# A change to a kernel

A Trainium2 kernel in raw Bass. Each change is traced through the code before it is run; then its result is given, and at the end why.

## The inputs

From the reference program:

~~~python
kernel_name = 'mk_gnn_resnorm_d2_gnn_r16_3ba587'
~~~

The reference program's inputs, by name, type and shape:

~~~text
x: float32 [625, 512]
src: int32 [20625]
dst: int32 [20625]
edge_type_2: int32 [20625]
L0_gnn_W: float32 [512, 512]
L0_gnn_b: float32 [512]
L0_gnn_gamma: float32 [512]
L0_gnn_beta: float32 [512]
L1_gnn_basis1: float32 [30, 512, 512]
L1_gnn_att1: float32 [2, 30]
L1_gnn_gate_w1: float32 [2, 512, 1]
L1_gnn_root1: float32 [512, 512]
L1_gnn_bias1: float32 [512]
L1_gnn_basis2: float32 [30, 512, 512]
L1_gnn_att2: float32 [2, 30]
L1_gnn_gate_w2: float32 [2, 512, 1]
L1_gnn_root2: float32 [512, 512]
L1_gnn_bias2: float32 [512]
~~~

## The kernel

This version passes the check below. Parts that the changes do not touch are left out, as marked.

~~~python
from contextlib import ExitStack
import numpy as np
import concourse.bass as bass
from concourse import mybir
F32 = mybir.dt.float32
F32R = mybir.dt.float32r
F16 = mybir.dt.float16
BF16 = mybir.dt.bfloat16
U16 = mybir.dt.uint16
I32 = mybir.dt.int32
ALU = mybir.AluOpType
ACT = mybir.ActivationFunctionType
AX = mybir.AxisListType
P = 128
N = 625
D = 512
E = 20625
NB = 30
R = 2
PC = 125
NC = N // PC
KC = D // P
N2 = N + 1
HALF = ((0, 320), (320, N2 - 320))
T = -(-E // P)
G = 6
NG = T // G
W = 32
WIN = R * W
BW = N - 1 + W
ROWS = T // 2
MAXW = -(-N // W)
V_GATE, V_BIAS1, V_B, V_GAMMA, V_BETA, NV = 0, 2 * R, 2 * R + 1, 2 * R + 2, 2 * R + 3, 2 * R + 4
assert T == NG * G and T == 2 * ROWS and G % 2 == 0
KB = 4
PB = NB * KB
CH = 8
SUB = 4
RING = 4
OH = 12
GA = 4
KEYS = NC * WIN
WBLK = 6
EPS = 1e-5
def gnn_block(nc, x, src, dst, etype, W0, b0, gamma, beta,
              basis1, att1, gate1, root1, bias1, basis2, att2, gate2, root2, bias2, out):
    ctx = ExitStack()
    def sem(name):
        return ctx.enter_context(nc.semaphore(name))
    def sb(name, shape, dt, scope=ctx):
        return scope.enter_context(nc.sbuf_tensor(name, shape, dt))
    def share(*phases):
        def length(tensors):
            return sum(int(np.prod(shape[1:])) * (2 if dt in (F16, BF16, U16) else 4) for _, shape, dt in tensors)
        made = {}
        for i, tensors in enumerate(phases):
            scope = ctx if i == len(phases) - 1 else ExitStack()
            for name, shape, dt in tensors:
                made[name] = sb(name, shape, dt, scope)
            if scope is ctx:
                rest = max(map(length, phases)) - length(tensors)
                if rest:
                    sb(f"after_{name}", [P, -(-rest // 4)], F32)
            else:
                scope.close()
        return made
    with ctx:
        reg_r = share([("basis_ring", [P, RING, SUB, D], F32)], [("res", [PC, NC, D], F32)])
        ring, res = reg_r["basis_ring"], reg_r["res"]
        stage = sb("w_stage", [P, 2, 2, D], F32R)
        w_old = share([("oh_key", [P, OH, KEYS], F16), ("oh_diff", [P, 3, GA * P], F16),
                       ("oh_src", [P, 3, G * P], F16)],
# ... lines 73 to 79 left out
        reg_x = share([("B", [PC, NC, R, BW], U16), ("edgeT", [P, 3, T], F32), ("key", [P, T], F32),
                       ("key2", [P, T], F32), ("base_b", [P, NG], F32), ("beyond", [P, T], F32),
                       ("vec_rows_q", [NV, D], F32)],
                      [("hlT", [P, 2, KC, N2], F32R)])
# ... lines 84 to 98 left out
        w0T_full, w0T_lo, w0T_hi, hf, r1T, root2_raw, root2_lo, root2_hi = (
            reg_q[n] for n in ("w0T_full", "w0T_lo", "w0T_hi", "hf", "r1T", "root2_raw", "root2_lo", "root2_hi"))
# ... lines 101 to 110 left out
        mm = sb("mm", [ROWS, 2], F32)
        gmm = sb("gmm", [1, 4, NG], F32)
        base_i = sb("base_i", [1, NG], I32)
        spans = sb("spans", [1, MAXW], F32)
        more_f = sb("more_f", [1, 1], F32)
# ... lines 116 to 118 left out
        S = sb("S", [PB, 2, SUB, 32], F32)
# ... lines 120 to 133 left out
        psM = ctx.enter_context(nc.psum_tensor("psM", [P, 4, 512], F32))
        psE = ctx.enter_context(nc.psum_tensor("psE", [P, 2, 512], F32))
        psW = ctx.enter_context(nc.psum_tensor("psW", [P, 2, 512], F32))
# ... lines 137 to 142 left out
        basis_used = sem("basis_used")
        w_hi, w_lo = sem("w_hi"), sem("w_lo")
        w_moved = [sem(f"w_moved{i}") for i in range(2)]
        consts = sem("consts")
        round_step, gen_ready, gen_used, gen_added = (
            sem("round_step"), sem("gen_ready"), sem("gen_used"), sem("gen_added"))
        pchain = sem("pchain")
        ident_in = sem("ident_in")
        main_full = sem("main_full")
        free_act, free_dve = sem("free_act"), sem("free_dve")
        vchain = sem("vchain")
        achain = sem("achain")
# ... lines 155 to 158 left out
        diff_ready, src_ready = sem("diff_ready"), sem("src_ready")
        key_ready, adj_used = sem("key_ready"), sem("adj_used")
        win_added = sem("win_added")
        in_lo, in_hi = sem("in_lo"), sem("in_hi")
# ... lines 163 to 178 left out
        x_pe = {}
        uses, releaser = {}, []
        def use(name, by):
            uses[name] = len(releaser)
            releaser.append(by)
        for a in range(3):
            use(("edge", a), "dve")
# ... lines 186 to 196 left out
        for h in range(2):
            use(("dinv", h), "dve")
        NBB = -(-NC * R * NC // 4)
        BB_STEPS = [[]] + [[b for b in (2 * i, 2 * i + 1) if b < NBB] for i in range(2 * KC - 1)]
        assert sum(map(len, BB_STEPS)) == NBB
        for f in range(KC):
            for h in range(2):
                use(("agg0", f, h), "dve")
                for b in BB_STEPS[2 * f + h]:
                    use(("bb", b), "act")
        for c in range(NC):
            use(("g", c), "dve")
        EARLY = -(-HALF[0][1] // PC)
        for c in range(EARLY):
            use(("x1T", c), "dve")
        for h in range(2):
            for f in range(KC):
                use(("root1", f, h), "act")
                if h == 0 and EARLY + f < NC:
                    use(("x1T", EARLY + f), "dve")
        for L in range(2):
            for h in range(2):
                use(("gate_rows", L, h), "act")
            for c in range(NC):
                for r in range(R):
                    use(("Z", L, c, r), "dve")
                    if (c, r) == (0, 0):
                        use(("gate", L), "act")
            if L == 0:
                for h in range(2):
                    for f in range(KC):
                        use(("h", f, h), "dve")
        for c in range(NC):
            use(("out", c), "dve")
        def bank(name):
            return psM[:, uses[name] % 4, :]
        def wait_full(eng, name):
            eng.wait_ge(main_full, uses[name] + 1)
        def release(ins, name, by):
            assert releaser[uses[name]] == by
            ins.then_inc(free_act if by == "act" else free_dve, 1)
        def wait_free(pe, name):
            before = uses[name] - 4
            if before >= 0:
                by = releaser[before]
                pe.wait_ge(free_act if by == "act" else free_dve, releaser[:before + 1].count(by))
        def natural(ap):
            return ap.rearrange("p (k c u) -> p c u k", k=KB, c=KC)
        def in_q(ap):
            return ap.rearrange("p (c u k) -> p c u k", k=KB, c=KC)
        def q_as_natural(ap):
            return ap.rearrange("p (c u k) -> p k c u", k=KB, c=KC)
        def w_block(L, kc):
            b = L * KC + kc
            return w03[:, b % WBLK] if b % WBLK < 4 else w45[:, b % WBLK - 4]
        FIRST_XW = 3
        TURN_FIRST = 3
        TURN_AT = dict(zip((0, 1, 4, 8, 12, 16), range(TURN_FIRST, len(turned))))
        LOW_BEFORE = {2: [0], 3: [1], 4: [2], 5: [3], 6: [4]}
        for g, i in TURN_AT.items():
            if i > KC:
                LOW_BEFORE.setdefault(g + 2 + (i == KC + 1), []).append(i)
        LEAD = 2
        LATE_MOVES = 2 * (WBLK - KC) + CH
        MOVE_AFTER = 9
        def edge_rows(eng, a, v):
            whole = E // (2 * P)
            eng.dma_start(rows_i[0:whole, a], v[0:whole * 2 * P].rearrange("(t h e) -> t h e", h=2, e=P)) \
                .then_inc(edges_in, 16)
            eng.dma_start(rows_i[whole:ROWS, a].rearrange("t h e -> t (h e)")[:, 0:E - whole * 2 * P],
                          v[whole * 2 * P:E].rearrange("(t e) -> t e", t=1)).then_inc(edges_in, 16)
        block = ctx.enter_context(nc.Block())
        @block.sync
        def _(sp):
            sp.wait_ge(rows_set, 3)
            edge_rows(sp, 1, dst)
            for L, a in enumerate((att1, att2)):
                for r in range(R):
                    sp.dma_start(attp[:, L, r], a[r].unsqueeze(1).broadcast_to([NB, KB]),
                                 allow_slow_non_contiguous=True).then_inc(att_in, 16)
            def load(n):
                L, c, g = n // (CH * SUB), n // SUB % CH, n % SUB
                if n >= RING:
                    sp.wait_ge(basis_used, n - RING + 1)
                rows = (basis1, basis2)[L].rearrange("b (k c j g) o -> (b k) c g j o", k=KB, c=CH, j=4, g=SUB)
                sp.dma_start(ring[0:PB, n % RING], rows[:, c, g]).then_inc(basis_in[n % RING], 16)
            def move(cc):
                L, c = cc // CH, cc % CH
                sp.wait_ge(w_lo, cc + 1)
                if L * KC + c // 2 >= WBLK:
                    sp.wait_ge(main_full, uses[("Z", 0, NC - 1, R - 1)] + 1)
                elif L * KC + c // 2 >= 4:
                    sp.wait_ge(adj_used, T)
                for r in range(R):
                    for j in range(4):
                        sp.dma_start(w_block(L, c // 2)[64 * (c % 2) + 16 * j:64 * (c % 2) + 16 * j + 16, r]
                                     .bitcast(F32),
                                     stage[32 * j + 16 * r:32 * j + 16 * r + 16, cc % 2].bitcast(F32)
                                     ).then_inc(w_moved[cc % 2], 16)
            for n in range(2 * CH * SUB):
                load(n)
                if n == RING - 1:
                    for row, vec in ((V_GATE, gate1[:, :, 0]), (V_GATE + R, gate2[:, :, 0]), (V_BIAS1, bias1.unsqueeze(0)),
                                     (V_B, b0.unsqueeze(0)), (V_GAMMA, gamma.unsqueeze(0)), (V_BETA, beta.unsqueeze(0))):
                        sp.dma_start(vec_rows[row:row + vec.shape[0], :], vec).then_inc(vec_in, 16)
                cc, late = divmod(n - MOVE_AFTER, SUB)
                if 0 <= cc < LATE_MOVES and late == 0:
                    move(cc)
                if n == 2 * CH * SUB - 3:
                    move(LATE_MOVES)
                    move(LATE_MOVES + 1)
            for cc in range(LATE_MOVES + 2, 2 * CH):
                move(cc)
            for c in range(NC):
                sp.wait_ge(o_ready, c + 1)
                sp.dma_start(out.rearrange("(c p) o -> p c o", p=PC)[:, c], xs[:, c]).then_inc(out_done, 16)
            sp.wait_ge(out_done, 16 * NC)
        @block.gpsimd
        def _(pool):
            chained = [0]
            def link(ins):
                chained[0] += 1
                ins.then_inc(pchain, 1)
                pool.wait_ge(pchain, chained[0])
            at = E % P
            for a, value in enumerate((-1, N - 1, 0)):
                nc.gpsimd.memset(rows_i[64:ROWS, a, 1, at:], value).then_inc(rows_set, 1)
            pool.wait_ge(rows_set, 3)
            link(nc.gpsimd.memset(ident[:], 0.0))
            nc.gpsimd.affine_select(out=ident[:], in_=ident[:], compare_op=ALU.not_equal, fill=1.0, base=0,
                                    pattern=[[-1, P]], channel_multiplier=1).then_inc(consts, 1)
            nc.gpsimd.iota(iota_f[:], pattern=[[1, 640]], base=0, channel_multiplier=0,
                           allow_small_or_imprecise_dtypes=True).then_inc(consts, 1)
            nc.gpsimd.memset(mhalf[:], -0.5).then_inc(consts, 1)
            nc.gpsimd.memset(ones_f[:], 1.0).then_inc(consts, 1)
            nc.gpsimd.memset(BB[:, NC * R * N:].bitcast(F32), 0.0).then_inc(consts, 1)
            nc.gpsimd.memset(B[:], 0).then_inc(consts, 1)
            def diff(g):
                if g >= 3:
                    pool.wait_ge(src_ready, g - 2)
                nc.gpsimd.tensor_tensor(
                    oh_diff[:, g % 3, :].rearrange("p (t w) -> p t w", t=GA),
                    iota_f[:, 0:P].unsqueeze(1).broadcast_to([P, GA, P]),
                    edgeT[:, 0, g * G:g * G + GA].unsqueeze(2).broadcast_to([P, GA, P]),
                    ALU.subtract).then_inc(diff_ready, 1)
            pool.wait_ge(consts, 6)
            pool.wait_ge(place_ready, 1)
            diff(0)
            diff(1)
            for g in range(2, NG):
                for i in LOW_BEFORE.get(g, ()):
                    what, c = turned[i]
                    pool.wait_ge(in_hi, i + 1)
                    n = slice(c * PC, (c + 1) * PC)
                    lo, full, hi = (xT_lo[:, :, n], xT_full[:, :, n], xT_hi[:, :, n]) if what == "xT" else \
                        (w0T_lo[:, c, :], w0T_full[:, c, :], w0T_hi[:, c, :])
                    nc.gpsimd.tensor_tensor(lo, full, hi.bitcast(F32), ALU.subtract).then_inc(in_lo, 1)
                diff(g)
                if g == NG // 2:
                    pool.wait_ge(vec_in, 16 * 6)
                    nc.gpsimd.tensor_copy(in_q(vec_rows_q[:]), natural(vec_rows[:])).then_inc(vec_permuted, 1)
            def inverse_root(t, width, by=rstd_ready):
                nc.gpsimd.tensor_tensor(t, t, mhalf[0:t.shape[0], 0:width], ALU.pow).then_inc(by, 1)
            pool.wait_ge(deg_ready, 1)
            nc.gpsimd.tensor_tensor(dinv_p[:], deg[:], mhalf[0:PC, 0:NC], ALU.pow).then_inc(dinv_ready, 1)
# ... lines 362 to 383 left out
        def _(pe):
            last = [None]
            def mm3(o, l_hi, l_lo, r_hi, r_lo, start, stop):
                nc.tensor.matmul(o, l_hi, r_hi, start=start, stop=False)
                nc.tensor.matmul(o, l_hi, r_lo, start=False, stop=False)
                last[0] = nc.tensor.matmul(o, l_lo, r_hi, start=False, stop=stop)
            def done():
                last[0].then_inc(main_full, 1)
            def basis_part(n):
                cc, g = n // SUB, n % SUB
                if n == 0:
                    pe.wait_ge(ident_in, 2)
                if g == 0 and cc >= 2:
                    pe.wait_ge(w_lo, cc - 1)
                pe.wait_ge(basis_in[n % RING], 16 * (n // RING + 1))
                for j in range(4):
                    m = nc.tensor.matmul(psW[32 * j:32 * j + 32, cc % 2, :], S[:, cc // CH, g, :],
                                         ring[0:PB, n % RING, j, :], start=(g == 0), stop=(g == SUB - 1))
                m.then_inc(basis_used, 1)
            parts_done = [0]
            def basis_upto(n):
                for i in range(parts_done[0], n + 1):
                    basis_part(i)
                parts_done[0] = n + 1
# ... lines 408 to 421 left out
            wait_free(pe, "base")
            last[0] = nc.tensor.matmul(bank("base")[:, 0:NG], ones_f[0:1, :], gmm[0:1, 0, :], start=True, stop=True)
            done()
            def turn(i):
                what, c = turned[i]
                pe.wait_ge(x_in if what == "xT" else w0_in, 16)
                wait_free(pe, (what, c))
                for k in range(KC):
                    if what == "xT":
                        last[0] = nc.tensor.transpose(bank(("xT", c))[:, k * PC:(k + 1) * PC],
                                                      xs[:, c, k * P:(k + 1) * P], ident[0:PC, 0:PC])
                    else:
                        last[0] = nc.tensor.transpose(bank(("w0T", c))[:, k * P:(k + 1) * P],
                                                      w0_raw[:, k, c * P:(c + 1) * P], ident[:])
                done()
            def xw_part(i):
                c, k = i // KC, i % KC
                n = slice(c * PC, (c + 1) * PC)
                pe.wait_ge(in_lo, 2 + k if c == 0 else 1 + KC + c)
                if k == 0:
                    wait_free(pe, ("xw", c))
                mm3(bank(("xw", c))[0:PC, :], xT_hi[:, k, n], xT_lo[:, k, n], w0T_hi[:, k], w0T_lo[:, k],
                    k == 0, k == KC - 1)
                if k == KC - 1:
                    done()
            for i in range(TURN_FIRST):
                turn(i)
            basis_upto(LEAD - 1)
            for g in range(NG):
                if g in TURN_AT:
                    turn(TURN_AT[g])
                pe.wait_ge(src_ready, g + 1)
                if g >= 2:
                    pe.wait_ge(win_added, g - 1)
                for j in range(G):
                    t = g * G + j
                    pe.wait_ge(key_ready, t + 1)
                    nc.tensor.matmul(psE[0:PC, g % 2, 0:KEYS], oh_src[:, g % 3, j * P:j * P + PC],
                                     oh_key[:, t % OH, :], start=(j == 0), stop=(j == G - 1)).then_inc(adj_used, 1)
                if FIRST_XW <= g < FIRST_XW + NC * KC:
                    xw_part(g - FIRST_XW)
# ... lines 463 to 479 left out
            for s in range(NC):
                pe.wait_ge(at_ready, s + 1)
                for c in range(NC):
                    last[0] = nc.tensor.matmul(bank("deg")[0:PC, 2 * c:2 * c + 2], AT[:, s, c * PC:(c + 1) * PC],
                                               ones_r[:, 0:2], start=(s == 0 and c == 0),
                                               stop=(s == NC - 1 and c == NC - 1), skip_group_check=True)
            done()
            basis_upto(24)
# ... lines 488 to 495 left out
            for f in range(KC):
                for h, (a, n) in enumerate(HALF):
                    wait_free(pe, ("agg0", f, h))
                    for s in range(NC):
                        pe.wait_ge(z_ready, s + 1)
                        for i in range(2):
                            last[0] = nc.tensor.matmul(bank(("agg0", f, h))[:, 0:n], z[:, i, s, f * P:(f + 1) * P],
                                                       AT[:, s, a:a + n], start=(s == 0 and i == 0),
                                                       stop=(s == NC - 1 and i == 1))
                    done()
                    for b in BB_STEPS[2 * f + h]:
# ... lines 507 to 525 left out
            def x1_turned(c):
                pe.wait_ge(x1_ready, c + 1)
                wait_free(pe, ("x1T", c))
                for k in range(KC):
                    last[0] = nc.tensor.transpose(bank(("x1T", c))[:, k * PC:(k + 1) * PC],
                                                  xs[:, c, k * P:(k + 1) * P], ident[0:PC, 0:PC])
                done()
# ... lines 533 to 536 left out
            for h, (a, n) in enumerate(HALF):
                pe.wait_ge(t_ready, (EARLY, NC)[h])
                for f in range(KC):
# ... lines 540 to 543 left out
                    done()
                    if h == 0 and EARLY + f < NC:
                        x1_turned(EARLY + f)
                    basis_upto(39 + KC * h + f)
            def gates_and_z(L):
                if L == 0:
                    pe.wait_ge(gw_ready, 1)
                for h, (a, n) in enumerate(HALF):
# ... lines 552 to 554 left out
                    for k in range(KC):
                        for i in range(2):
                            last[0] = nc.tensor.matmul(bank(("gate_rows", L, h))[0:2 * R, 0:n],
                                                       gw_hl[:, L, k].rearrange("p i r -> p (i r)"),
                                                       hlT[:, i, k, a:a + n], start=(k + i == 0),
                                                       stop=(k == KC - 1 and i == 1))
                    done()
                for b in range(2):
                    pe.wait_ge(w_moved[b], 128 * (CH // 2) * (L + 1))
                for c in range(NC):
                    n = slice(c * PC, (c + 1) * PC)
                    for r in range(R):
                        wait_free(pe, ("Z", L, c, r))
                        for k in range(KC):
                            w = w_block(L, k)
                            mm3(bank(("Z", L, c, r))[0:PC, :], hlT[:, 0, k, n], hlT[:, 1, k, n], w[:, r, 0], w[:, r, 1],
                                k == 0, k == KC - 1)
# ... lines 572 to 583 left out
            for h, (a, n) in enumerate(HALF):
                for f in range(KC):
                    wait_free(pe, ("h", f, h))
                    for d in range(NC):
                        if f == 0 and h == 0:
                            pe.wait_ge(zg_ready, R * (d + 1))
                        for r in range(R):
                            at = (d * R + r) * N + a
                            for i in range(2):
                                last[0] = nc.tensor.matmul(bank(("h", f, h))[:, 0:n], zg[:, i, d, r, f * P:(f + 1) * P],
                                                           BB[:, at:at + n], start=(d + r + i == 0),
                                                           stop=(d == NC - 1 and r + i == 2))
                    done()
                    basis_upto(min(58 + KC * h + f, 2 * CH * SUB - 1))
            gates_and_z(1)
            for c in range(NC):
# ... lines 600 to 606 left out
                for d in range(NC):
                    if c == 0:
                        pe.wait_ge(zg_ready, R * NC + R * (d + 1))
                    for r in range(R):
                        at = (d * R + r) * N + c * PC
                        for i in range(2):
                            last[0] = nc.tensor.matmul(bank(("out", c))[0:PC, :], BB[:, at:at + PC], zg[:, i, d, r, :],
                                                       start=False, stop=(d == NC - 1 and r + i == 2))
                done()
        @block.scalar
        def _(act):
            act.wait_ge(rows_set, 3)
            edge_rows(act, 0, src)
            edge_rows(act, 2, etype)
            act.dma_start(xs[:], x.rearrange("(c p) o -> p c o", p=PC)).then_inc(x_in, 16)
            act.dma_start(w0_raw[:], W0.rearrange("(c p) o -> p c o", p=P)).then_inc(w0_in, 16)
            chained = [0]
            def link(ins):
                chained[0] += 1
                ins.then_inc(achain, 1)
                act.wait_ge(achain, chained[0])
            def w_part(cc):
                act.wait_ge(basis_used, SUB * (cc + 1))
                if cc >= 2:
                    act.wait_ge(w_moved[cc % 2], 128 * (cc // 2))
                hi, full = stage[:, cc % 2, 0, :], psW[:, cc % 2, :]
                if cc < CH:
                    hi, full = in_q(hi), natural(full)
                nc.scalar.activation(hi, full, ACT.Copy).then_inc(w_hi, 1)
            def places(g):
                act.wait_ge(diff_ready, g + 1)
                link(nc.scalar.activation(oh_diff[:, g % 3, :], oh_diff[:, g % 3, :], ACT.Abs))
                if g >= 3:
                    act.wait_ge(adj_used, G * (g - 2))
                nc.scalar.activation(oh_src[:, g % 3, 0:GA * P], oh_diff[:, g % 3, :], ACT.Relu,
                                     bias=ones_f[:, 0:1], scale=-1.0).then_inc(src_ready, 1)
            def parts(full, hi, ps, name):
                wait_full(act, name)
                nc.scalar.activation(hi, ps, ACT.Copy).then_inc(achain, 1)
                chained[0] += 1
                ins = nc.scalar.activation(full, ps, ACT.Copy)
                ins.then_inc(achain, 1)
                chained[0] += 1
                act.wait_ge(achain, chained[0])
                act.sem_inc(free_act, 1)
                act.sem_inc(in_hi, 1)
            act.wait_ge(consts, 4)
            def turned_parts(i):
                what, c = turned[i]
                n = slice(c * PC, (c + 1) * PC)
                if what == "xT":
                    parts(xT_full[:, :, n], xT_hi[:, :, n],
                          bank(("xT", c))[:, 0:KC * PC].rearrange("p (k n) -> p k n", k=KC), ("xT", c))
                else:
                    parts(w0T_full[:, c, :], w0T_hi[:, c, :], bank(("w0T", c)), ("w0T", c))
            for i in range(TURN_FIRST):
                turned_parts(i)
                if i < 2:
                    places(i)
            for g in range(NG):
                if g >= 2:
                    places(g)
                if g >= FIRST_XW + KC + 1 and (g - FIRST_XW - KC - 1) % KC == 0:
                    c = (g - FIRST_XW - KC - 1) // KC
                    wait_full(act, ("xw", c))
                    release(nc.scalar.activation(xw[:, c, :], bank(("xw", c))[0:PC, :], ACT.Copy), ("xw", c), "act")
                if g in TURN_AT:
                    turned_parts(TURN_AT[g])
                if g % 5 == 0 and g:
                    w_part(g // 5 - 1)
            wait_full(act, "vec")
            link(nc.scalar.activation(vecT[:].rearrange("p i k v -> p (i k v)"), bank("vec")[:, 0:2 * KC * NV], ACT.Copy))
            act.sem_inc(free_act, 1)
            act.sem_inc(vec_ready, 1)
            w_part(5)
            act.wait_ge(free_act, releaser[:uses[("xw", NC - 1)] + 1].count("act"))
            act.wait_ge(dinv_ready, 1)
            for c in range(NC):
                nc.scalar.activation(z[:, 0, c, :], xw[:, c, :], ACT.Copy, scale=dinv_p[:, c:c + 1]).then_inc(z_hi, 1)
            act.wait_ge(z_ready, NC)
            for f in range(KC + 1):
                for b in [b for step in BB_STEPS[2 * f:2 * f + 2] for b in step]:
                    n = min(4, NC * R * NC - 4 * b)
                    wait_full(act, ("bb", b))
                    release(nc.scalar.activation(BB[:, 4 * b * PC:(4 * b + n) * PC].rearrange("p (b n) -> p b n", b=n),
                                                 bank(("bb", b)).bitcast(U16)[0:PC, 0:n * P]
                                                 .rearrange("p (b n) -> p b n", b=n)[:, :, 0:PC], ACT.Copy),
                            ("bb", b), "act")
                if f == 2:
                    w_part(6)
                if f == KC:
                    for kc in range(KC):
                        act.dma_start(root1_raw[:, kc], root1.rearrange("(k c u) o -> c u k o", k=KB, c=KC)[kc]) \
                            .then_inc(root1_in, 16)
                if f:
                    act.wait_ge(bn_ready, f)
                    nc.scalar.activation(hf[:, f - 1, :], hf[:, f - 1, :], ACT.Gelu, bias=bn[:, 1, f - 1:f],
                                         scale=bn[:, 0, f - 1:f]).then_inc(gelu_done, 1)
            w_part(7)
            def x1_hi(c):
                wait_full(act, ("x1T", c))
                nc.scalar.activation(hlT[:, 0, :, c * PC:(c + 1) * PC],
                                     bank(("x1T", c))[:, 0:KC * PC].rearrange("p (k n) -> p k n", k=KC),
                                     ACT.Copy).then_inc(t_hi, 1)
            for c in range(NC):
                act.wait_ge(rstd_ready, KC + 1 + c)
                nc.scalar.activation(xs[:, c, :], x_sum[:, c, :], ACT.Identity, bias=lnm[:, 1, c:c + 1],
                                     scale=lrs[:, c:c + 1]).then_inc(x1_ready, 1)
                for k in ((), (0,), (1,), (2, 3), ())[c]:
                    act.wait_ge(root1_in, 16 * KC)
                    nc.scalar.activation(in_q(root1_hi[:, k]), natural(root1_raw[:, k]), ACT.Copy).then_inc(root_hi, 1)
            act.wait_ge(free_act, releaser[:uses[("bb", NBB - 1)] + 1].count("act"))
            for c in range(EARLY):
                x1_hi(c)
            w_part(8)
            for h, (a, n) in enumerate(HALF):
                for f in range(KC):
                    wait_full(act, ("root1", f, h))
                    n = min(n, N - a)
                    release(nc.scalar.activation(r1T[:, f, a:a + n], bank(("root1", f, h))[:, 0:n], ACT.Identity,
                                                 bias=vecT[:, 0, f, V_BIAS1:V_BIAS1 + 1]), ("root1", f, h), "act")
                    if h == 0 and EARLY + f < NC:
                        x1_hi(EARLY + f)
                    if (h, f) in ((0, 1), (1, 1)):
                        w_part(9 + h)
            def gates_and_z(L):
# ... lines 733 to 744 left out
                for c in range(NC):
                    for r in range(R):
                        wait_full(act, ("Z", L, c, r))
                        nc.scalar.activation(zg[:, 0, c, r, :], bank(("Z", L, c, r))[0:PC, :], ACT.Copy,
                                             scale=gate[:, L, c, r:r + 1]).then_inc(zg_hi, 1)
                    if L == 0 and c in (0, 2, 4):
                        w_part(11 + c // 2)
                    if L == 1 and c == 1:
                        act.wait_ge(root2_in, 16 * KC)
                        nc.scalar.activation(root2_hi[:], root2_raw[:], ACT.Copy).then_inc(root_hi, 1)
# ... lines 755 to 765 left out
        def _(dve):
            chained = [0]
            def link(ins):
                chained[0] += 1
                ins.then_inc(vchain, 1)
                dve.wait_ge(vchain, chained[0])
# ... lines 772 to 784 left out
            for a in range(3):
                wait_full(dve, ("edge", a))
                to, ps = (ap.rearrange(how, h=2) for ap, how in ((edgeT[:, a, :], "p (t h) -> p h t"),
                                                                 (bank(("edge", a))[:, 0:T], "p (h t) -> p h t")))
                link(v.tensor_copy(to, ps) if a < 2 else
                     v.tensor_scalar(to, ps, 0.0, float(W), ALU.not_equal, ALU.mult))
                dve.sem_inc(free_dve, 1)
            chunk = beyond
            link(v.tensor_scalar(chunk[:], edgeT[:, 0, :], float(PC), None, ALU.is_ge))
            for c in range(2, NC):
                link(v.scalar_tensor_tensor(out=chunk[:], in0=edgeT[:, 0, :], scalar=float(c * PC), in1=chunk[:],
                                            op0=ALU.is_ge, op1=ALU.add))
            link(v.scalar_tensor_tensor(out=edgeT[:, 0, :], in0=chunk[:], scalar=-float(PC), in1=edgeT[:, 0, :],
                                        op0=ALU.mult, op1=ALU.add))
            dve.sem_inc(place_ready, 1)
            link(v.scalar_tensor_tensor(out=edgeT[:, 2, :], in0=chunk[:], scalar=float(WIN), in1=edgeT[:, 2, :],
                                        op0=ALU.mult, op1=ALU.add))
            wait_full(dve, "minmax")
            for i, op in enumerate((ALU.min, ALU.max)):
                last = v.tensor_reduce(gmm[0:1, i, :], bank("minmax")[0:1, i * ROWS:(i + 1) * ROWS]
                                       .rearrange("p (g t) -> p g t", t=G // 2), AX.X, op)
            link(last)
            dve.sem_inc(free_dve, 1)
            dve.sem_inc(base_ready, 1)
            v.tensor_copy(base_i[:], gmm[0:1, 0, :])
            link(v.tensor_tensor(gmm[0:1, 2, :], gmm[0:1, 1, :], gmm[0:1, 0, :], ALU.subtract))
            link(v.tensor_reduce(gmm[0:1, 3, 0:1], gmm[0:1, 2, :], AX.X, ALU.max))
            link(v.tensor_scalar(spans[:], iota_f[0:1, 1:MAXW + 1], float(W), gmm[0:1, 3, 0:1], ALU.mult, ALU.is_le))
            link(v.tensor_reduce(more_f[:], spans[:], AX.X, ALU.add))
            link(v.tensor_copy(more_i[:], more_f[:]))
            wait_full(dve, "base")
            link(v.tensor_copy(base_b[:], bank("base")[:, 0:NG]))
            dve.sem_inc(free_dve, 1)
            link(v.tensor_tensor(key2[:].rearrange("p (g t) -> p g t", t=G),
                                 edgeT[:, 1, :].rearrange("p (g t) -> p g t", t=G),
                                 base_b[:].unsqueeze(2).broadcast_to([P, NG, G]), ALU.subtract))
            link(v.tensor_scalar(key[:], key2[:], float(W), 1000.0, ALU.is_ge, ALU.mult))
            link(v.tensor_tensor(key[:], key[:], key2[:], ALU.add))
            link(v.tensor_tensor(key[:], key[:], edgeT[:, 2, :], ALU.add))
            dve.wait_ge(att_in, 16 * 2 * R)
            link(v.memset(S[:], 0.0))
            for L in range(2):
                for g in range(SUB):
                    for r in range(R):
                        last = v.tensor_scalar(S[:, L, g, 16 * r + 4 * g:16 * r + 4 * g + 4], mask4[:],
                                               attp[:, L, r:r + 1], None, ALU.mult)
            last.then_inc(ident_in, 1)
            def w_part(cc):
                dve.wait_ge(w_hi, cc + 1)
                lo, full, hi = stage[:, cc % 2, 1, :], psW[:, cc % 2, :], stage[:, cc % 2, 0, :].bitcast(F32)
                if cc < CH:
                    lo, full, hi = in_q(lo), natural(full), in_q(hi)
                v.tensor_tensor(lo, full, hi, ALU.subtract).then_inc(w_lo, 1)
            def add_window(g):
                at = nc.values_load(base_i[0:1, g:g + 1], engines=[mybir.EngineType.DVE], min_val=0, max_val=N - 1)
                dve.wait_ge(adj_used, min(T, G * (g + 1)))
                to = B[:, :, :, bass.ds(at, W)]
                link(v.tensor_tensor(to, to, psE[0:PC, g % 2, 0:NC * WIN].rearrange("p (c t w) -> p c t w", c=NC, t=R),
                                     ALU.add))
                dve.sem_inc(win_added, 1)
            for t in range(T):
                if t >= OH:
                    dve.wait_ge(adj_used, t - OH + 1)
                if t % G >= GA:
                    v.tensor_scalar(oh_src[:, t // G % 3, t % G * P:(t % G + 1) * P], iota_f[:, 0:P],
                                    edgeT[:, 0, t:t + 1], None, ALU.is_equal)
                v.tensor_scalar(oh_key[:, t % OH, :], iota_f[:, 0:KEYS], key[:, t:t + 1], None, ALU.is_equal) \
                    .then_inc(key_ready, 1)
                if t % G == G // 2 and t > G:
                    add_window(t // G - 1)
                if t % (5 * G) == 5 * G - 1:
                    w_part(t // (5 * G))
            add_window(NG - 2) if (T - 1) % G < G // 2 else None
            add_window(NG - 1)
            more = nc.values_load(more_i[0:1, 0:1], engines=[mybir.EngineType.DVE], min_val=0, max_val=N // W)
            with dve.If(more > 0):
                ROUND = 8
                v.tensor_copy(tile_f[:].rearrange("p (g t) -> p g t", t=G),
                              gmm[0:1, 0, :].unsqueeze(2).broadcast_to([1, NG, G])).then_inc(round_step, 1)
                dve.wait_ge(round_step, 1)
                with dve.Fori(0, more) as r:
                    steps = (
                        lambda: v.tensor_scalar(key2[:], key2[:], float(W), None, ALU.subtract),
                        lambda: v.tensor_scalar(key[:], key2[:], float(W), 1000.0, ALU.is_ge, ALU.mult),
                        lambda: v.tensor_scalar(beyond[:], key2[:], 0.0, 1000.0, ALU.is_lt, ALU.mult),
                        lambda: v.tensor_tensor(key[:], key[:], beyond[:], ALU.add),
                        lambda: v.tensor_tensor(key[:], key[:], key2[:], ALU.add),
                        lambda: v.tensor_tensor(key[:], key[:], edgeT[:, 2, :], ALU.add),
                        lambda: v.tensor_scalar(tile_f[:], tile_f[:], float(W), float(N - 1), ALU.add, ALU.min),
                        lambda: v.tensor_copy(tile_i[:], tile_f[:]))
                    for i, step in enumerate(steps):
                        if i:
                            dve.wait_ge(round_step, r * ROUND + i + 1)
                        step().then_inc(round_step, 1)
                    with dve.Fori(0, T) as t:
                        dve.wait_ge(round_step, (r + 1) * ROUND + 1)
                        v.tensor_scalar(oh_src[:, 0, 0:P], iota_f[:, 0:P], edgeT[:, 0, bass.ds(t, 1)], None, ALU.is_equal)
                        v.tensor_scalar(oh_key[:, 0, :], iota_f[:, 0:KEYS], key[:, bass.ds(t, 1)], None,
                                        ALU.is_equal).then_inc(gen_ready, 1)
                        at = nc.values_load(tile_i[0:1, bass.ds(t, 1)], engines=[mybir.EngineType.DVE], min_val=0,
                                            max_val=N - 1)
                        to = B[:, :, :, bass.ds(at, W)]
                        dve.wait_ge(gen_used, r * T + t + 1)
                        v.tensor_tensor(to, to, psE[0:PC, 0, 0:NC * WIN]
                                        .rearrange("p (c t w) -> p c t w", c=NC, t=R), ALU.add).then_inc(gen_added, 1)
                        dve.wait_ge(gen_added, r * T + t + 1)
            for c in range(NC):
                link(v.tensor_tensor(AT[:, c], B[:, c, 0, 0:N2], B[:, c, 1, 0:N2], ALU.add))
                d = AT[:, c, c * PC:(c + 1) * PC]
                v.tensor_tensor(d, d.bitcast(F32), ident[0:PC, 0:PC], ALU.add).then_inc(at_ready, 1)
            w_part(5)
            wait_full(dve, "deg")
            link(v.tensor_copy(deg[:], bank("deg")[0:PC, 0:2 * NC:2]))
            dve.sem_inc(free_dve, 1)
            dve.sem_inc(deg_ready, 1)
            dve.wait_ge(dinv_ready, 1)
            for c in range(NC):
                last = v.tensor_scalar(diag[:, c, :], ident[0:PC, 0:PC], dinv_p[:, c:c + 1], None, ALU.mult)
            last.then_inc(diag_ready, 1)
            for c in range(NC):
                dve.wait_ge(z_hi, c + 1)
                v.scalar_tensor_tensor(out=z[:, 1, c, :], in0=xw[:, c, :], scalar=dinv_p[:, c:c + 1],
                                       in1=z[:, 0, c, :].bitcast(F32), op0=ALU.mult, op1=ALU.subtract) \
                    .then_inc(z_ready, 1)
            for h, (c0, c1) in enumerate(((0, 4), (4, NC))):
                wait_full(dve, ("dinv", h))
                link(v.tensor_copy(dinv_b[:, c0 * PC:c1 * PC], bank(("dinv", h))[:, 0:(c1 - c0) * PC]))
                dve.sem_inc(free_dve, 1)
            def bn_finish(f):
                e = slice(f, f + 1)
                dve.wait_ge(rstd_ready, f + 1)
                link(v.tensor_tensor(bn[:, 0, e], bn[:, 2, e], vecT[:, 1, f, V_GAMMA:V_GAMMA + 1], ALU.mult))
                link(v.tensor_tensor(bn[:, 3, e], bn[:, 3, e], bn[:, 0, e], ALU.mult))
                v.tensor_tensor(bn[:, 1, e], bn[:, 3, e], vecT[:, 1, f, V_BETA:V_BETA + 1], ALU.add).then_inc(bn_ready, 1)
            for f in range(KC):
                e = slice(f, f + 1)
                for h, (a, n) in enumerate(HALF):
# ... lines 922 to 925 left out
                    last = v.bn_stats(bst[:, f, h, :], hf[:, f, a:a + n])
                    if h == 0 and f:
                        bn_finish(f - 1)
                if f == 2:
                    w_part(6)
                link(last)
                link(v.bn_aggr(bag[:, f, :], bst[:, f].rearrange("p h s -> p (h s)")))
                v.tensor_scalar(bn[:, 2, e], bag[:, f, 1:2], EPS, None, ALU.add).then_inc(var_ready, 1)
                if f == 0:
                    dve.wait_ge(vec_ready, 1)
# ... lines 936 to 938 left out
            def statistics(c, full):
                link(v.bn_stats(lst[:, c, :], full))
                link(v.bn_aggr(lag[:, c, :], lst[:, c, :]))
            def variance(c):
                v.tensor_scalar(lrs[:, c:c + 1], lag[:, c, 1:2], EPS, None, ALU.add).then_inc(var_ready, 1)
            def normalise(c, full, ready):
                dve.wait_ge(rstd_ready, KC + NC + 1 + c)
                v.tensor_scalar(xs[:, c, :], full, lag[:, c, 0:1], lrs[:, c:c + 1], ALU.subtract, ALU.mult) \
                    .then_inc(ready, 1)
            def residual_sum(c):
                wait_full(dve, ("g", c))
                link(v.scalar_tensor_tensor(out=in_q(x_sum[:, c, :]), in0=natural(xs[:, c, :]), scalar=2.0,
                                            in1=natural(bank(("g", c))[0:PC, :]), op0=ALU.mult, op1=ALU.add))
                dve.sem_inc(free_dve, 1)
            residual_sum(0)
            for c in range(NC):
                v.bn_stats(lst[:, c, :], x_sum[:, c, :]).then_inc(vchain, 1)
                chained[0] += 1
                if c + 1 < NC:
                    residual_sum(c + 1)
                else:
                    dve.wait_ge(vchain, chained[0])
                link(v.bn_aggr(lag[:, c, :], lst[:, c, :]))
                v.tensor_scalar(lnm[:, 0, c:c + 1], lag[:, c, 0:1], -1.0, None, ALU.mult)
                variance(c)
                if c == 1:
                    w_part(7)
            dve.wait_ge(free_act, releaser[:uses[("bb", NBB - 1)] + 1].count("act"))
            v.memset(hlT[:, :, :, N:N2].bitcast(F32), 0.0)
            def x1_lo(c):
                dve.wait_ge(t_hi, c + 1)
                n = slice(c * PC, (c + 1) * PC)
                ins = v.tensor_tensor(hlT[:, 1, :, n], bank(("x1T", c))[:, 0:KC * PC].rearrange("p (k n) -> p k n", k=KC),
                                      hlT[:, 0, :, n].bitcast(F32), ALU.subtract)
                link(ins)
                dve.sem_inc(free_dve, 1)
                dve.sem_inc(t_ready, 1)
# ... lines 976 to 985 left out
            def z_parts(L):
                dve.wait_ge(gate_ready, L + 1)
                for c in range(NC):
                    for r in range(R):
                        u = (L * NC + c) * R + r
                        dve.wait_ge(zg_hi, u + 1)
                        link(v.scalar_tensor_tensor(out=zg[:, 1, c, r, :], in0=bank(("Z", L, c, r))[0:PC, :],
                                                    scalar=gate[:, L, c, r:r + 1], in1=zg[:, 0, c, r, :].bitcast(F32),
                                                    op0=ALU.mult, op1=ALU.subtract))
                        dve.sem_inc(free_dve, 1)
                        dve.sem_inc(zg_ready, 1)
                    if L == 0 and c in (0, 2, 4):
                        w_part(11 + c // 2)
                    if L == 1 and c == 2:
                        dve.wait_ge(root_hi, KC + 1)
                        v.tensor_tensor(root2_lo[:], root2_raw[:], root2_hi[:].bitcast(F32), ALU.subtract) \
# ... lines 1002 to 1033 left out
_INS = ["x", "src", "dst", "edge_type_2", "L0_gnn_W", "L0_gnn_b", "L0_gnn_gamma", "L0_gnn_beta",
        "L1_gnn_basis1", "L1_gnn_att1", "L1_gnn_gate_w1", "L1_gnn_root1", "L1_gnn_bias1",
        "L1_gnn_basis2", "L1_gnn_att2", "L1_gnn_gate_w2", "L1_gnn_root2", "L1_gnn_bias2"]
def kernel(**inputs):
# ... lines 1038 to 1041 left out
    for name in _INS:
        a = np.ascontiguousarray(inputs[name])
        arrays[f"in_{name}_dram"] = a
        args.append(nc.dram_tensor(f"in_{name}_dram", a.shape, mybir.dt.from_np(a.dtype), kind="ExternalInput").ap())
    out = nc.dram_tensor("out_0_dram", (N, D), F32, kind="ExternalOutput").ap()
# ... lines 1047 to 1050 left out
~~~

## The check

Each version is built for the chip and then run in the instruction-level simulator with its race detector on. The run must end, and the outputs must be finite and agree with the reference within bounds. A version can fail by a data race, a semaphore race, a deadlock, NaN or inf, wrong values, a read of memory that it has not written, or a refusal by the build. The simulator fills memory that was never written with NaN and refuses most reads of bytes that still belong to an earlier tile.

## Change 1, to the kernel above

~~~diff
--- before.py
+++ after.py
@@ -252,10 +252,11 @@
         FIRST_XW = 3
         TURN_FIRST = 3
         TURN_AT = dict(zip((0, 1, 4, 8, 12, 16), range(TURN_FIRST, len(turned))))
+        EVICT_AT = {g + (g > 1): i for g, i in TURN_AT.items()}
         LOW_BEFORE = {2: [0], 3: [1], 4: [2], 5: [3], 6: [4]}
         for g, i in TURN_AT.items():
             if i > KC:
-                LOW_BEFORE.setdefault(g + 2 + (i == KC + 1), []).append(i)
+                LOW_BEFORE.setdefault(g + 3, []).append(i)
         LEAD = 2
         LATE_MOVES = 2 * (WBLK - KC) + CH
         MOVE_AFTER = 9
@@ -280,19 +281,20 @@
                     sp.wait_ge(basis_used, n - RING + 1)
                 rows = (basis1, basis2)[L].rearrange("b (k c j g) o -> (b k) c g j o", k=KB, c=CH, j=4, g=SUB)
                 sp.dma_start(ring[0:PB, n % RING], rows[:, c, g]).then_inc(basis_in[n % RING], 16)
-            def move(cc):
+            def move(cc, pieces=range(4 * R)):
                 L, c = cc // CH, cc % CH
-                sp.wait_ge(w_lo, cc + 1)
-                if L * KC + c // 2 >= WBLK:
-                    sp.wait_ge(main_full, uses[("Z", 0, NC - 1, R - 1)] + 1)
-                elif L * KC + c // 2 >= 4:
-                    sp.wait_ge(adj_used, T)
-                for r in range(R):
-                    for j in range(4):
-                        sp.dma_start(w_block(L, c // 2)[64 * (c % 2) + 16 * j:64 * (c % 2) + 16 * j + 16, r]
-                                     .bitcast(F32),
-                                     stage[32 * j + 16 * r:32 * j + 16 * r + 16, cc % 2].bitcast(F32)
-                                     ).then_inc(w_moved[cc % 2], 16)
+                if pieces[0] == 0:
+                    sp.wait_ge(w_lo, cc + 1)
+                    if L * KC + c // 2 >= WBLK:
+                        sp.wait_ge(main_full, uses[("Z", 0, NC - 1, R - 1)] + 1)
+                    elif L * KC + c // 2 >= 4:
+                        sp.wait_ge(adj_used, T)
+                for i in pieces:
+                    r, j = i // 4, i % 4
+                    sp.dma_start(w_block(L, c // 2)[64 * (c % 2) + 16 * j:64 * (c % 2) + 16 * j + 16, r]
+                                 .bitcast(F32),
+                                 stage[32 * j + 16 * r:32 * j + 16 * r + 16, cc % 2].bitcast(F32)
+                                 ).then_inc(w_moved[cc % 2], 16)
             for n in range(2 * CH * SUB):
                 load(n)
                 if n == RING - 1:
@@ -300,8 +302,8 @@
                                      (V_B, b0.unsqueeze(0)), (V_GAMMA, gamma.unsqueeze(0)), (V_BETA, beta.unsqueeze(0))):
                         sp.dma_start(vec_rows[row:row + vec.shape[0], :], vec).then_inc(vec_in, 16)
                 cc, late = divmod(n - MOVE_AFTER, SUB)
-                if 0 <= cc < LATE_MOVES and late == 0:
-                    move(cc)
+                if 0 <= cc < LATE_MOVES:
+                    move(cc, range(2 * late, 2 * late + 2))
                 if n == 2 * CH * SUB - 3:
                     move(LATE_MOVES)
                     move(LATE_MOVES + 1)
@@ -670,8 +672,8 @@
                     c = (g - FIRST_XW - KC - 1) // KC
                     wait_full(act, ("xw", c))
                     release(nc.scalar.activation(xw[:, c, :], bank(("xw", c))[0:PC, :], ACT.Copy), ("xw", c), "act")
-                if g in TURN_AT:
-                    turned_parts(TURN_AT[g])
+                if g in EVICT_AT:
+                    turned_parts(EVICT_AT[g])
                 if g % 5 == 0 and g:
                     w_part(g // 5 - 1)
             wait_full(act, "vec")
@@ -850,11 +852,11 @@
                                     edgeT[:, 0, t:t + 1], None, ALU.is_equal)
                 v.tensor_scalar(oh_key[:, t % OH, :], iota_f[:, 0:KEYS], key[:, t:t + 1], None, ALU.is_equal) \
                     .then_inc(key_ready, 1)
-                if t % G == G // 2 and t > G:
-                    add_window(t // G - 1)
+                if t % G == 1 and t > 2 * G:
+                    add_window(t // G - 2)
                 if t % (5 * G) == 5 * G - 1:
                     w_part(t // (5 * G))
-            add_window(NG - 2) if (T - 1) % G < G // 2 else None
+            add_window(NG - 2)
             add_window(NG - 1)
             more = nc.values_load(more_i[0:1, 0:1], engines=[mybir.EngineType.DVE], min_val=0, max_val=N // W)
             with dve.If(more > 0):
~~~

### Trace

1. The hunks, in order.
 - `EVICT_AT` is new, and `LOW_BEFORE` for i > KC becomes `g + 3`. These touch the order of psM evictions, `in_hi`, `in_lo` and `free_act`.
 - `move` takes `pieces`. It touches `w_lo`, `w_moved`, `stage` and the w blocks.
 - The load loop calls two pieces per trip, for four trips per `cc`.
 - The ScalarE loop evicts by `EVICT_AT`.
 - DVE calls `add_window(t // G - 2)` at `t % G == 1`, and the tail `add_window(NG - 2)` becomes unconditional. These touch psE, B and `win_added`.

2. Constants: T = ceil(20625/128) = 162, G = 6, NG = 27, KC = 4, NC = 5, SUB = 4, CH = 8, R = 2. With `len(turned)` taken as 9 (5 xT, 4 w0T), `TURN_AT` = {0:3, 1:4, 4:5, 8:6, 12:7, 16:8} and `EVICT_AT` = {0:3, 1:4, 5:5, 9:6, 13:7, 17:8}. For i = 5, 6, 7, 8 the lows were at 7, 10, 14, 18 and become 7, 11, 15, 19. No key collides in either dictionary.

3. Is every window added exactly once? The first trip is t = 13 (13 > 12, 13 % 6 = 1), giving window 0. t = 19 gives 1, t = 79 gives 11, and t = 157 gives 24. The tail adds 25 and 26. t = 7 is excluded by `t > 2 * G`. That makes 27 additions, in order, so `win_added` ends at 27 as before.

4. Can PE reuse a psE bank too early? PE group g waits `win_added >= g - 1`, met once window g-2 has been added. While DVE reads bank (g-2) % 2, PE can be only in group g-1, on the other bank. `link` waits on `vchain` before `sem_inc(win_added)`, so the count follows completion. The read itself waits `adj_used >= 6 * (g - 1)`, the end of group g-2. Both sides of each bank are ordered.

5. Does the later addition close a cycle? PE group g needs DVE past t = 6g+1. Before that, DVE waits `adj_used >= 6g - 10` for its oh_key slot and 6g - 6 for the window. Both are met by groups up to g-2. Those groups need keys below 6g - 6, already issued, and windows up to g-4, added at t = 6(g-2)+1. At g = 26, t = 157 waits for 146 and then 150, which groups 0 to 24 supply. No cycle here.

6. What about DVE `w_part(0)` at t = 29, which now precedes the window 3 addition (old t = 27, new t = 31)? It waits `w_hi >= 1`, from ScalarE g = 5. At that moment `win_added` is 3 (t = 13, 19, 25), so PE can finish group 4 and stops at group 5's `win_added >= 4`. In the old code PE passed that wait, but stopped at `key_ready >= 31`, since only keys 0 to 29 were issued. Between those two waits only `wait_ge` lines stand, so PE does no less work than before. The basis parts issued inside the loop are in lines left out, but the point where PE stops has not moved across any of them. The same holds at t = 59, 89, 119 and 149.

7. ScalarE at g = 5 now runs `turned_parts(5)` before `w_part(0)`. Can that stall? It needs turn(5), issued at the start of PE group 4, which step 6 shows reachable. `places(5)` needs `adj_used >= 18`, groups 0 to 2, and diff(5), which Pool issues with no wait on i = 5 (low i = 5 is at 7). It proceeds.

8. `free_act` is a plain count, so the ScalarE release order must equal the use order. PE finishes turns 5, 6, 7, 8 at g = 4, 8, 12, 16, and xw0 to xw4 at the ends of g = 6, 10, 14, 18, 22. `main_full` therefore requires the order i5, xw0, i6, xw1, i7, xw2, i8, xw3, xw4; the `use` lines are left out, but this order is forced. The new ScalarE order is i5 at 5, xw0 at 8, i6 at 9, xw1 at 12, i7 at 13, xw2 at 16, i8 at 17, xw3 at 20, xw4 at 24. The sequence matches, so no bank is declared free for the wrong tenant.

9. Do the freed banks come in time? Four uses back from i6 (PE g = 8) is i3; from xw1 (g = 7), i4; from i7 (g = 12), i5, evicted at 5; from xw2 (g = 11), xw0, released at 8; from i8 (g = 16), i6, evicted at 9; from xw3 (g = 15), xw1, released at 12; from xw4 (g = 19), i7, evicted at 13. ScalarE reaches each of these needing only earlier PE groups.

10. Lows: Pool at g = 11 waits `in_hi >= 7`, given by ScalarE g = 9, which needs turn(6) at PE g = 8 and diff(9), both earlier. At g = 15 it needs i7 from 13; at g = 19, i8 from 17. PE `xw_part` waits 7 at g = 11 for c = 2, 8 at g = 15 and 9 at g = 19, each after that group's adjacency matmuls. Pool issues the low just before diff of the same g, and PE passes `src_ready` g+1 only after that diff. The low therefore precedes the wait in the flow. Its completion is held by `in_lo`, incremented on the instruction.

11. Split moves: `late` 0 to 3 gives range(0,2), (2,4), (4,6), (6,8), and i//4, i%4 cover r = 0, 1 and j = 0 to 3 once each. LATE_MOVES = 12, so cc 0 to 11 occupy n = 9 to 56. At n = 61 the whole moves 12 and 13 follow, with the default range. `w_moved` still rises by 128 per move, and piece 0 carries the waits ahead of the other pieces on the same issuing queue.

12. Can the delayed last piece starve ScalarE? `w_part(cc)` waits for move(cc-2), whose last pair now follows `load(4cc + 4)`, which waits `basis_used >= 4cc + 1`. `w_part(cc)` itself already waits for 4cc + 4, so no new demand falls on PE. For cc = 2: load(12) waits 9 against 12. For cc = 13: load(56) waits 53 against 56. The next `w_lo` wait, move(cc-1) at n = 4cc + 5 (at n = 61 for cc = 13), comes afterwards. For L = 0, PE's `w_moved` 512 per parity needs n = 40, hence 37 parts, and PE has run up to 46 by then. This closes.

13. Could a stage slot be overwritten between pieces, or two moves mix on one semaphore? move(2) starts after `w_lo >= 3`, which follows ScalarE `w_part(2)`, which waited `w_moved[0] >= 128`, a full total. The Trainium skill's DMA page says only the complete increment shows landed data, and only complete totals are waited for. Slot and counts stay ordered.

14. Weighing: no shape, operand or allocation changes. The riskiest new access is DVE's later read of psE and update of B. It is held by `pe.wait_ge(win_added, g - 1)` and `adj_used`, and step 6 shows it adds no stall cycle. The second risk is the `free_act` order, closed in step 8. The forecast is a pass, with the unseen basis schedule and `use` list as the residue.

Verdict before the run: it passes the check (chance of passing: 92 in 100).

### Result

The version passed the check.

## Why change 1 passed

A near version failed with a data race:

~~~text
RaceCondition: Single-core race (core 0)
READ(w0T_full) without proper synchronization with prior op WRITE(w0T_full) which is Activation instruction #24, but this READ is only synchronized with Activation instructions through #22.
Prior Instruction I-2520 : ACT Activation out=[dt.float32@w0T_full_set+1536:[[2048, 128], [1, 512]]] in=[dt.float32@psM_set+512:[[2048, 128], [1, 512]], 0, 1, 0] func=ActivationFunctionType.Copy  update:S[achain]++1
[cut]
~~~

From that version to this one (the hunks that bear on the fault; 2 others are left out):

~~~diff
--- before.py
+++ after.py
@@ -252,6 +252,6 @@
         FIRST_XW = 3
         TURN_FIRST = 3
-        TURN_LAG = 1
         TURN_AT = dict(zip((0, 1, 4, 8, 12, 16), range(TURN_FIRST, len(turned))))
+        EVICT_AT = {g + (g > 1): i for g, i in TURN_AT.items()}
         LOW_BEFORE = {2: [0], 3: [1], 4: [2], 5: [3], 6: [4]}
         for g, i in TURN_AT.items():
@@ -672,8 +673,6 @@
                     wait_full(act, ("xw", c))
                     release(nc.scalar.activation(xw[:, c, :], bank(("xw", c))[0:PC, :], ACT.Copy), ("xw", c), "act")
-                if g - TURN_LAG in TURN_AT and g >= 2 * TURN_LAG:
-                    turned_parts(TURN_AT[g - TURN_LAG])
-                elif g in (0, 1):
-                    turned_parts(TURN_AT[g])
+                if g in EVICT_AT:
+                    turned_parts(EVICT_AT[g])
                 if g % 5 == 0 and g:
                     w_part(g // 5 - 1)
~~~

The delicate place is the count on `in_hi`. Pool accepts turn i on `pool.wait_ge(in_hi, i + 1)`, so each turn must be evicted once, in order. `EVICT_AT = {g + (g > 1): i for g, i in TURN_AT.items()}` yields keys 0, 1, 5, 9, 13, 17 for i = 3 to 8, one each.

The near version tested `g - TURN_LAG in TURN_AT and g >= 2 * TURN_LAG`, else `g in (0, 1)`. Turn 4 ran at g = 1 by the `elif`, and again at g = 2, because g - 1 = 1 is a key. The first eviction already brings `in_hi` to 5, which admits Pool's low for turn 4 before diff(6). Nothing orders the second Copy into `w0T_full` against that low's read.

The message fits: offset 1536 is c = 3, which is turn 4. Counting ScalarE's six DMA starts, the repeated full Copy is #24, and #22 is the Relu of `places(2)`, which Pool has seen through `src_ready` >= 3 in diff(5). The message does not name the reader; likely it is that Pool subtraction. The rule is the code's own count, and the message confirms the missing order. The extra increment would also let later lows start one eviction early (not run).

On a chip. No chip run of this version is shown, and a pass in the simulator leaves that open.

The trace in hindsight. The forecast was right. Step 2 decided it by listing `EVICT_AT` with every turn once; steps 8 and 10 carried that into the `free_act` order and the `in_hi` counts. Step 10 tried only the lows of turns 6 to 8, not turn 4, where the near version broke; turn 4 is evicted at g = 1, before its low at g = 6. Step 2 assumed `len(turned)` is 9, step 8 inferred the use order, and step 6 leaned on basis parts in left-out lines. The pass in the simulator settles those doubts for this build and the checker, including the later window additions and the split moves.

To carry over. When the trips at which a counted producer runs are moved, list every trip including the first ones and check that each item occurs exactly once. A repeated item writes again after its reader's count is met.
